# Second-layer dense stage started inside the tail of the first GCN aggregation, on three engines and with other PSUM banks

A Trainium2 kernel in raw Bass, reviewed for correctness before it was run.

## The reference

~~~python
import numpy as np
import jax
import jax.numpy as jnp
def _softmax(x, axis=-1):
    return jax.nn.softmax(x, axis=axis)
def _gelu(x):
    return jax.nn.gelu(x, approximate=True)
def _silu(x):
    return jax.nn.silu(x)
def _sigmoid(x):
    return jax.nn.sigmoid(x)
def _layernorm(x, axis=-1, eps=1e-05):
    m = jnp.mean(x, axis=axis, keepdims=True)
    v = jnp.var(x, axis=axis, keepdims=True)
    return (x - m) / jnp.sqrt(v + eps)
def _scatter_add(tgt, idx, src, axis=0):
    return tgt.at[idx].add(src)
def _segment_sum(src, seg, n):
    return jax.ops.segment_sum(src, seg, n)
kernel_name = 'mk_gnn_preln_d2_gnn_r8_27dfb2'
def setup_inputs(seed: int=0):
    np.random.seed(seed)
    _w = jnp.asarray
    def _rec_inputs():
        import jax
        import jax.numpy as jnp
        _gk = jax.random.key(seed)
        x = -0.0002117 + 1 * jax.random.normal(jax.random.fold_in(_gk, 1), (6250, 512), jnp.float32)
        src = jax.random.randint(jax.random.fold_in(_gk, 2), (100000,), 0, 6250, jnp.int32)
        dst = jnp.minimum((6250 * jax.random.uniform(jax.random.fold_in(_gk, 3), (100000,)) ** 2.0).astype(jnp.int32), 49999)
        _o = jnp.argsort(dst, stable=True)
        src = src[_o]
        dst = dst[_o]
        return (x, src, dst)
    x, src, dst = _rec_inputs()
    def _L0_gnn_setup():
        import jax, jax.numpy as jnp
        import numpy as np
        N = 6250
        E = 50000
        IN_FEATS = 512
        HEADS = 8
        OUT_FEATS = 64
        NEG_SLOPE = 0.2
        key = jax.random.key(seed)
        ks = jax.random.split(key, 12)
        HF = HEADS * OUT_FEATS
        s = 1.0 / np.sqrt(IN_FEATS)
        inp = {'feat': jax.random.normal(ks[0], (N, IN_FEATS), dtype=jnp.float32), 'src': jax.random.randint(ks[1], (E,), 0, N, dtype=jnp.int32), 'dst': jax.random.randint(ks[2], (E,), 0, N, dtype=jnp.int32), 'W_src': jax.random.normal(ks[3], (IN_FEATS, HF), dtype=jnp.float32) * s, 'b_src': jax.random.normal(ks[4], (HF,), dtype=jnp.float32) * 0.01, 'W_dst': jax.random.normal(ks[5], (IN_FEATS, HF), dtype=jnp.float32) * s, 'b_dst': jax.random.normal(ks[6], (HF,), dtype=jnp.float32) * 0.01, 'W_val': jax.random.normal(ks[7], (IN_FEATS, HF), dtype=jnp.float32) * s, 'b_val': jax.random.normal(ks[8], (HF,), dtype=jnp.float32) * 0.01, 'attn_l': jax.random.normal(ks[9], (HEADS, OUT_FEATS), dtype=jnp.float32) * 0.1, 'attn_r': jax.random.normal(ks[10], (HEADS, OUT_FEATS), dtype=jnp.float32) * 0.1}
        return inp
    _L0_gnn_all = _L0_gnn_setup()
    _L0_gnn_in = {k: v for k, v in _L0_gnn_all.items() if k in ('W_src', 'b_src', 'W_dst', 'b_dst', 'W_val', 'b_val', 'attn_l', 'attn_r')}
    del _L0_gnn_all
    def _L1_gnn_setup():
        import jax, jax.numpy as jnp
        import numpy as np
        N_NODES = 6250
        N_EDGES = 50000
        D = 512
        SELF_LOOP_W = 2.0
        def _gcn_layer(x, W, b, src, dst, n_nodes):
            h = x @ W
            ones = jnp.ones(src.shape[0], dtype=h.dtype)
            deg = jax.ops.segment_sum(ones, dst, num_segments=n_nodes) + SELF_LOOP_W
            dinv = jnp.where(deg > 0, jax.lax.rsqrt(deg), 0.0)
            norm = dinv[src] * dinv[dst]
            msgs = h[src] * norm[:, None]
            agg = jax.ops.segment_sum(msgs, dst, num_segments=n_nodes)
            agg = agg + h * (SELF_LOOP_W * dinv * dinv)[:, None]
            return agg + b
        key = jax.random.key(seed)
        k0, k1, k2, k3 = jax.random.split(key, 4)
        t_rep = jax.random.normal(k0, (N_NODES, D), dtype=jnp.float32)
        edge_index = jax.random.randint(k1, (2, N_EDGES), 0, N_NODES, dtype=jnp.int64)
        W1 = jax.random.normal(k2, (D, D), dtype=jnp.float32) / np.sqrt(D).astype(np.float32)
        b1 = jnp.zeros((D,), jnp.float32)
        W2 = jax.random.normal(k3, (D, D), dtype=jnp.float32) / np.sqrt(D).astype(np.float32)
        b2 = jnp.zeros((D,), jnp.float32)
        return {'t_rep': t_rep, 'edge_index': edge_index, 'W1': W1, 'b1': b1, 'W2': W2, 'b2': b2}
    _L1_gnn_all = _L1_gnn_setup()
    _L1_gnn_in = {k: v for k, v in _L1_gnn_all.items() if k in ('W1', 'b1', 'W2', 'b2')}
    del _L1_gnn_all
    return {'x': x, 'src': src, 'dst': dst, 'L0_gnn_W_src': _L0_gnn_in['W_src'], 'L0_gnn_b_src': _L0_gnn_in['b_src'], 'L0_gnn_W_dst': _L0_gnn_in['W_dst'], 'L0_gnn_b_dst': _L0_gnn_in['b_dst'], 'L0_gnn_W_val': _L0_gnn_in['W_val'], 'L0_gnn_b_val': _L0_gnn_in['b_val'], 'L0_gnn_attn_l': _L0_gnn_in['attn_l'], 'L0_gnn_attn_r': _L0_gnn_in['attn_r'], 'L1_gnn_W1': _L1_gnn_in['W1'], 'L1_gnn_b1': _L1_gnn_in['b1'], 'L1_gnn_W2': _L1_gnn_in['W2'], 'L1_gnn_b2': _L1_gnn_in['b2']}
def reference(x, src, dst, L0_gnn_W_src, L0_gnn_b_src, L0_gnn_W_dst, L0_gnn_b_dst, L0_gnn_W_val, L0_gnn_b_val, L0_gnn_attn_l, L0_gnn_attn_r, L1_gnn_W1, L1_gnn_b1, L1_gnn_W2, L1_gnn_b2):
    import jax
    import jax.numpy as jnp
    def _L0_gnn_ref(feat, src, dst, W_src, b_src, W_dst, b_dst, W_val, b_val, attn_l, attn_r):
        import jax, jax.numpy as jnp
        import numpy as np
        N = 6250
        E = 50000
        IN_FEATS = 512
        HEADS = 8
        OUT_FEATS = 64
        NEG_SLOPE = 0.2
        feat_src = (feat @ W_src + b_src).reshape(N, HEADS, OUT_FEATS)
        feat_dst = (feat @ W_dst + b_dst).reshape(N, HEADS, OUT_FEATS)
        feat_v = (feat @ W_val + b_val).reshape(N, HEADS, OUT_FEATS)
        el = jnp.einsum('nhf,hf->nh', feat_src, attn_l)
        er = jnp.einsum('nhf,hf->nh', feat_dst, attn_r)
        e = el[src] + er[dst]
        e = jnp.where(e >= 0, e, NEG_SLOPE * e)
        e_max = jax.ops.segment_max(e, dst, num_segments=N)
        e_max = jnp.where(jnp.isfinite(e_max), e_max, 0.0)
        exp_e = jnp.exp(e - e_max[dst])
        denom = jax.ops.segment_sum(exp_e, dst, num_segments=N)
        a = exp_e / jnp.maximum(denom[dst], 1e-16)
        msg = feat_v[src] * a[:, :, None]
        rst = jax.ops.segment_sum(msg, dst, num_segments=N)
        return rst.reshape(N, HEADS * OUT_FEATS)
    def _L1_gnn_ref(t_rep, edge_index, W1, b1, W2, b2):
        import jax, jax.numpy as jnp
        import numpy as np
        N_NODES = 6250
        N_EDGES = 50000
        D = 512
        SELF_LOOP_W = 2.0
        def _gcn_layer(x, W, b, src, dst, n_nodes):
            h = x @ W
            ones = jnp.ones(src.shape[0], dtype=h.dtype)
            deg = jax.ops.segment_sum(ones, dst, num_segments=n_nodes) + SELF_LOOP_W
            dinv = jnp.where(deg > 0, jax.lax.rsqrt(deg), 0.0)
            norm = dinv[src] * dinv[dst]
            msgs = h[src] * norm[:, None]
            agg = jax.ops.segment_sum(msgs, dst, num_segments=n_nodes)
            agg = agg + h * (SELF_LOOP_W * dinv * dinv)[:, None]
            return agg + b
        src, dst = (edge_index[0], edge_index[1])
        x = _gcn_layer(t_rep, W1, b1, src, dst, N_NODES)
        x = jax.nn.relu(x)
        x = _gcn_layer(x, W2, b2, src, dst, N_NODES)
        x = jax.nn.relu(x)
        return x
    edge_index = jnp.stack([src, dst])
    h = jnp.maximum(_layernorm(x, axis=-1), 0.0)
    x = x + _L0_gnn_ref(h, src, dst, L0_gnn_W_src, L0_gnn_b_src, L0_gnn_W_dst, L0_gnn_b_dst, L0_gnn_W_val, L0_gnn_b_val, L0_gnn_attn_l, L0_gnn_attn_r)
    h = jnp.maximum(_layernorm(x, axis=-1), 0.0)
    x = x + _L1_gnn_ref(h, edge_index, L1_gnn_W1, L1_gnn_b1, L1_gnn_W2, L1_gnn_b2)
    return x
_drawn_inputs = setup_inputs
def setup_inputs(seed=0):
    import zlib
    import numpy as np
    out = dict(_drawn_inputs(seed))
    spreads = {'L1_gnn_b1': (0.0, 0.1), 'L1_gnn_b2': (0.0, 0.1)}
    factors = {'L0_gnn_b_src': 8.0,
     'L0_gnn_W_dst': 2.978,
     'L0_gnn_b_dst': 8.0,
     'L0_gnn_b_val': 6.481,
     'L0_gnn_attn_r': 2.827}
    for name, (base, spread) in spreads.items():
        noise = np.random.default_rng([zlib.crc32(name.encode()), seed]).standard_normal(out[name].shape)
        drawn = base * np.exp(spread * noise) if base else spread * noise
        out[name] = jnp.asarray(drawn.astype(out[name].dtype))
    for name, factor in factors.items():
        out[name] = (out[name] * factor).astype(out[name].dtype)
    return out
~~~

## The kernel before

This version passed the check below.

Parts that the change does not touch are left out, as marked.

~~~python
import numpy as np
import concourse.bass as bass
from concourse import mybir
from contextlib import ExitStack
F32 = mybir.dt.float32
BF16 = mybir.dt.bfloat16
F16 = mybir.dt.float16
I32 = mybir.dt.int32
ALU = mybir.AluOpType
ACT = mybir.ActivationFunctionType
AX = mybir.AxisListType
ds = bass.ds
P = 128
N, E, D, H = 6250, 100000, 512, 8
F = D // H
KC = D // P
TILES = -(-N // P)
NP = TILES * P
LAST = N - (TILES - 1) * P
J = -(-E // P)
EP = J * P
SLOTS = 8
BANKS = 4
AW = D + H
# ... lines 25 to 33 left out
CUT = Cut(2)
CHUNK_BLOCKS = -(-J // P)
UNITS = J // 2
RING = (6, 8)
SIXTH = -(-2 ** 16 // 6)
GE = CUT.edges
GROUPS = CUT.groups
SP = CUT.steps
XL = 8
OS = 8
EARLY_X1 = 20
LATE_X1 = 16
ENDS = 16
LAG = 2
OFFS = 8
WORD = 1023
MSGS = 3
PAIRS = 3
WB = 12
ROW = 391
ROWS = EP // ROW
SEEK = 7
GROUPED = (0, 8, 24, TILES)
XACT = 3
AHEAD = 8
GCOLS = 194
PCOLS = J - GCOLS
PB = -(-PCOLS // P)
Q = 4
ZW = 184
KT = 4
NA = -(-TILES // KT)
PICKS_RUN = 12
V1 = 9
V_AT = (V1 + 18, V1 + 25)
EXP_AT = (V1 + 31, V1 + 32)
W_AT = (V1 + 36, V1 + 37, V1 + 37, V1 + 38, V1 + 39, V1 + 39, TILES, TILES)
HT = 4
ER_LOAD = 104
RDEN = 8
XR = 4
SHORT = 3
BIG = 1e38
EPS = 1e-5
SLOPE = 0.2
class Step:
    def __init__(self, k, j, count, inner, turn=None):
        self.k, self.j, self.count, self.inner, self.turn = k, j, count, inner, turn
    def live(self, lag=0):
        return self.inner or 0 <= self.k - lag < self.count
    def past(self, n, lag=0):
        return self.inner or self.k - lag >= n
def pipelined(eng, count, unroll, lag, body, tail=0):
    lo = -(-(lag + unroll) // unroll) * unroll
    hi = lo + (count - tail - lo) // unroll * unroll
    for k in range(lo):
        body(Step(k, k % unroll, count, False, k // unroll))
    if hi > lo:
# ... lines 92 to 96 left out
def build(nc, x, src, dst, W_src, b_src, W_dst, b_dst, W_val, b_val, attn_l, attn_r, W1, b1, W2, b2, out):
    ctx = ExitStack()
    with ctx:
        def sb(name, shape, dt=F32):
            return ctx.enter_context(nc.sbuf_tensor(name, shape, dt))
        def ps(name, shape):
            return ctx.enter_context(nc.psum_tensor(name, shape, F32))
        def sem(name):
            return ctx.enter_context(nc.semaphore(name))
        def dram(name, shape, dt=F32):
            return nc.dram_tensor(name, shape, dt, kind="Internal").ap()
# ... lines 108 to 348 left out
        def _(dve):
# ... lines 350 to 546 left out
            def pick(s):
# ... lines 548 to 559 left out
                if s.live(2):
# ... lines 561 to 563 left out
                    dve.tensor_tensor(picked[:, par, :, :, :],
                                      sum_ps[(s.j - 2) % 4][:, 0:Q * NA * H].rearrange("p (q h a) -> p q h a", q=Q, h=H),
                                      a_hot[:, par, :, :].unsqueeze(2).to_broadcast([P, Q, H, NA]),
                                      ALU.mult).then_inc(el_masked, 1)
                if s.live(3):
                    g, par = s.k - 3, (s.j - 3) % 2
# ... lines 570 to 687 left out
            def aggregate_weighted(a):
                offs, need, slot = [None], [None], [None]
                def step(s):
                    if s.j % OFFS == 0:
                        if s.live():
# ... lines 693 to 700 left out
                    if s.live():
                        weights = w_ps[s.j // WB][:, s.j % WB, :].rearrange("p (c h) -> p c h", c=2)
                        if s.j % WB == 0:
                            dve.wait_ge(w_ps_set, s.turn * 2 + (s.j // WB + 1))
                        if s.j % 2 == 0:
                            dve.wait_ge(a["rows_ready"], need[0][s.j % OFFS // 2] & WORD)
                        got = rows_wmat[:, ds(slot[0][s.j % OFFS], 2 * AW)].rearrange("p (c n) -> p c n", c=2)
                        dve.tensor_tensor(msgs[:, s.j % MSGS, :, 0:D].rearrange("p c (h f) -> p c h f", f=F),
                                          got[:, :, 0:D].rearrange("p c (h f) -> p c h f", f=F),
                                          weights.unsqueeze(3).to_broadcast([P, 2, H, F]), ALU.mult).then_inc(msg_set, 1)
                    if s.live(LAG):
                        w, bank = s.k - LAG, (s.j - LAG) % PAIRS
                        dve.wait_ge(a["step_sum"], w + 1)
                        if s.past(1, LAG):
                            dve.wait_ge(a["acc_added"], 2 * w)
                        o = offs[0][s.j % OFFS]
                        for half, bank_ps in enumerate((sum_ps[bank], half_ps[bank])):
                            part = big[:, ds(o + half * (AW // 2), AW // 2)]
                            dve.tensor_tensor(part, part, bank_ps[:, 0:AW // 2], ALU.add).then_inc(a["acc_added"], 1)
                pipelined(dve, SP, 2 * WB, LAG, step)
            def aggregate(a):
                offs = [None]
                def step(s):
                    if s.j % OFFS == 0:
                        offs[0] = load_offs(s.k)
                    if s.live(LAG):
                        w, bank = s.k - LAG, (s.j - LAG) % BANKS
                        dve.wait_ge(a["step_sum"], w + 1)
                        if s.past(1, LAG):
                            dve.wait_ge(a["acc_added"], w)
                        o = offs[0][s.j % OFFS]
                        dve.tensor_tensor(big[:, ds(o, D)], big[:, ds(o, D)], sum_ps[bank][:, :], ALU.add).then_inc(a["acc_added"], 1)
                pipelined(dve, SP, OFFS, LAG, step)
            dve.wait_ge(tabs_in, 64)
            dve.wait_ge(big_zeroed, 1)
            aggregate_weighted(agg[0])
            def bank_out(m, s, lag):
                if s.live(lag):
                    t, par = s.k - lag, (s.j - lag) % 2
                    dve.wait_ge(m["turned"], t + 1)
                    if s.past(2, lag):
                        dve.wait_ge(m["summed"], t - 1)
                    dve.tensor_copy(rows[:, 4 + par, :], tr[par][:, :]).then_inc(m["hT_set"], 1)
            dve.wait_ge(bval_in, 16)
            dve.wait_ge(agg[0]["acc_added"], 2 * SP)
            den = big[:, :].rearrange("p (t n) -> p t n", n=AW)[:, :, D:AW]
            def invert(lo, hi, before):
                dve.tensor_scalar(rden[:, lo:hi, :], den[:, lo:hi, :], 1e-16, None, ALU.max).then_inc(rden_set, 1)
# ... lines 749 to 752 left out
            def begin_tile(s):
                t = s.k
                a_t = acc(t).rearrange("p (h f) -> p h f", f=F)
                dve.tensor_tensor(a_t, a_t, rden[:, t, :].unsqueeze(2).to_broadcast([P, H, F]),
                                  ALU.mult).then_inc(xr_scaled, 1)
                dve.wait_ge(xr_in[s.j], (t - s.j) * (16 // XR) + (16 + xr_before[s.j]))
                dve.scalar_tensor_tensor(xr_ring[:, s.j, :], bias[:, :], ind[:, ds(t, 1)], xr_ring[:, s.j, :],
                                         ALU.mult, ALU.add).then_inc(xb_set, 1)
            def tile_moments(t, par):
                wait_alone("dve", dve, x1_set, t + 1)
                dve.bn_stats(x1_stats[:, par, :], acc(t)).then_inc(x1_stat, 1)
                wait_alone("dve", dve, x1_stat, t + 1)
                dve.bn_aggr(mv[:, par, :], x1_stats[:, par, :]).then_inc(x1_var, 1)
            def tile_scale(t, par, reused):
                dve.wait_ge(x1_std, t + 1)
                if reused:
                    dve.wait_ge(mids[0]["h_set"], t - 1)
                dve.reciprocal(rstd[:, par:par + 1], std[:, par:par + 1]).then_inc(x1_rstd, 1)
                dve.wait_ge(x1_rstd, t + 1)
                dve.tensor_scalar(nmr[:, par:par + 1], mv[:, par, 0:1], rstd[:, par:par + 1], -1.0,
                                  ALU.mult, ALU.mult).then_inc(x1_nmr, 1)
            def residual(s):
                first_tiles = not s.inner and s.k < SHORT + 3
                if not s.inner and s.k == RDEN - 2:
                    invert(RDEN, TILES, 2)
                if s.live():
                    begin_tile(s)
                if s.live(1):
                    tile_moments(s.k - 1, (s.j - 1) % 2)
                if first_tiles and 1 <= s.k <= SHORT:
                    tile_scale(s.k - 1, (s.k - 1) % 2, s.k >= 3)
                if s.live(2) and not (first_tiles and s.k - 2 < SHORT):
                    tile_scale(s.k - 2, s.j % 2, s.past(2, 2))
                if first_tiles and 2 <= s.k < SHORT + 2:
                    bank_out(mids[0], s, 2)
                if not (first_tiles and s.k - 3 < SHORT):
                    bank_out(mids[0], s, 3)
            pipelined(dve, TILES, XR, 3, residual)
            dve.wait_ge(mids[0]["seeded"], TILES)
            aggregate(agg[1])
            dve.wait_ge(b_in[0], 16)
            dve.wait_ge(agg[1]["acc_added"], SP)
            def between(s):
                if s.live():
                    t = s.k
                    dve.scalar_tensor_tensor(acc(t), acc(t), dinv[:, ds(t, 1)], bias[:, :],
                                             ALU.mult, ALU.add).then_inc(mids[1]["y_set"], 1)
                bank_out(mids[1], s, 2)
                if s.live(4):
                    t = s.k - 4
                    dve.wait_ge(mids[1]["seeded"], t + 1)
                    dve.scalar_tensor_tensor(acc(t), b2_row, small[:, 6, ds(t, 1)], acc(t),
                                             ALU.mult, ALU.add).then_inc(b_added, 1)
            dve.wait_ge(b_in[1], 16)
            pipelined(dve, TILES, 2, 4, between)
            dve.wait_ge(b_added, TILES)
            aggregate(agg[2])
            def finish(t, x1):
                dve.wait_ge(relu_set, t + 1)
                dve.tensor_tensor(acc(t), acc(t), x1, ALU.add).then_inc(out_set, 1)
            dve.wait_ge(x1_early_in, 16 * EARLY_X1)
            for t in range(EARLY_X1):
                finish(t, x1_early(t))
            dve.wait_ge(x1_in[0], 16 * LATE_X1 + x1_before[0])
            for k in range(TILES - EARLY_X1):
                if k >= LATE_X1 and k % 2 == 0:
                    n = 1 + (k - LATE_X1) // 2
                    dve.wait_ge(x1_in[n], 16 * min(2, TILES - EARLY_X1 - k) + x1_before[n])
                finish(k + EARLY_X1, gcn_ring[:, late_slot(k), :])
        def load_x(eng, c):
            eng.dma_start(big[:, c * XL * D:(c + 1) * XL * D].rearrange("p (t d) -> p t d", d=D),
                          x[c * XL * P:(c + 1) * XL * P, :].rearrange("(t p) d -> p t d", p=P)).then_inc(x_in[c], 16)
        @block.sync
        def _(sp):
# ... lines 827 to 852 left out
            sp.dma_start(first(TILES - 1)[0:LAST, :], x[(TILES - 1) * P:N, :]).then_inc(x_in[TILES // XL], 16)
            sp.dma_start(bias[:, :], on_all(b_val)).then_inc(bval_in, 16)
            dst_flat = dst_line.rearrange("(p j) -> p j", j=J)
            for t in range(TILES):
                sp.wait_ge(hT_set, t + 1)
                sp.dma_start(ht_tab[t, :, :], ht_out(t % HT)).then_inc(ht_kept[t % HT], 16)
                if t in (8, 11):
# ... lines 860 to 866 left out
                if t == 30:
                    sp.wait_ge(folded, 10)
                    sp.dma_start(wmat[:, :, 0:D], W_val.rearrange("(k p) n -> p k n", p=P)).then_inc(wval_in, 16)
                if t == 36:
                    with nc.allow_non_contiguous_dma(reason="single dst at the borders of partitions"):
# ... lines 872 to 876 left out
            sp.dma_start(er_tab[0:EP, :].rearrange("(p j) h -> p (j h)", j=J).rearrange("p (r n) -> p r n", n=ZW),
                         zeros.unsqueeze(1).to_broadcast([P, J * H // ZW, ZW])).then_inc(er_zeroed, 16)
            sp.wait_ge(h_set, TILES)
            sp.wait_ge(dve_prep, marks["ends_of_units"])
            sp.dma_start(ends_tab, g_i[0]).then_inc(ends_kept, 16)
# ... lines 882 to 893 left out
            def load_tabs():
                sp.wait_ge(ends_kept, 16)
                sp.wait_ge(tabs_kept, 48)
                sp.dma_start(ends_row[:, 0:UNITS], ends_tab).then_inc(tabs_in, 16)
                for n in range(2):
                    sp.dma_start(slot_row[n], slot_tab[n].rearrange("b p -> (b p)")[0:SP].rearrange(
# ... lines 900 to 912 left out
            def refill(done, units):
# ... lines 914 to 916 left out
                for n in range(units):
                    sp.wait_ge(done, ends[n] & WORD if n < units - 1 else SP)
                    for c in range(2):
                        load_x1(2 * n + c)
# ... lines 921 to 944 left out
            sp.wait_ge(msg_set, SP)
            sp.wait_ge(agg[0]["onehot_set"], SP)
            def load_xr(t, slot):
                sp.dma_start(xr_ring[:, slot, :], x[ds(t * P, P), :]).then_inc(xr_in[slot], 16)
            for t in range(2):
                load_xr(t, t)
            sp.dma_start(wmat[:, :, 0:D], W1.rearrange("(k p) n -> p k n", p=P)).then_inc(mids[0]["w_in"], 16)
            for t in range(2, XR):
                load_xr(t, t)
            def keep_table(m, tab, s, lag):
                if s.live(lag):
                    t, par = s.k - lag, (s.j - lag) % 2
                    sp.wait_ge(m["tab_set"], t + 1)
                    sp.dma_start(tab[ds(t * P, P), :], rows[:, 6 + par, :]).then_inc(m["kept"][par], 16)
            def residual(s):
                if s.live(2):
                    t = s.k - 2
                    sp.wait_ge(x1_set, t + 1)
                    sp.dma_start(x1_tab[ds(t * P, P), :], acc(t)).then_inc(x1_kept[s.j % 2], 16)
                    ahead = t + XR
                    if s.inner or ahead < TILES - 1:
# ... lines 966 to 970 left out
            sp.wait_ge(xb_set, TILES)
            sp.dma_start(bias[:, :], on_all(b1)).then_inc(b_in[0], 16)
            sp.wait_ge(x1_set, TILES)
            sp.dma_start(b2_row, on_all(b2)).then_inc(b_in[1], 16)
            sp.wait_ge(mids[0]["summed"], TILES)
            sp.dma_start(wmat[:, :, 0:D], W2.rearrange("(k p) n -> p k n", p=P)).then_inc(mids[1]["w_in"], 16)
            all_kept(sp, x1_kept)
            count_rows(agg[1])
            sp.wait_ge(agg[1]["step_sum"], SP)
            for t in range(8):
                sp.dma_start(x1_early(t), x1_tab[t * P:(t + 1) * P, :]).then_inc(x1_early_in, 16)
            def between(s):
                keep_table(mids[1], h3_tab, s, 0)
            pipelined(sp, TILES, 2, 0, between)
            all_kept(sp, mids[1]["kept"])
            sp.wait_ge(b_added, TILES)
            for t in range(8, EARLY_X1):
                sp.dma_start(x1_early(t), x1_tab[t * P:(t + 1) * P, :]).then_inc(x1_early_in, 16)
# ... lines 989 to 998 left out
        def _(pool):
# ... lines 1000 to 1021 left out
            for s, w in enumerate((W_src_sb, W_dst_sb)):
                pool.tensor_tensor(bfold[:, s, :], bsd_sb[:, s, :], attn_sb[:, s, :], ALU.mult).then_inc(dve_setup, 1)
                pool.tensor_tensor(fold[:, s, :, :], w[:, :, :], attn_sb[:, s, :].unsqueeze(1).to_broadcast([P, KC, D]),
                                   ALU.mult).then_inc(dve_setup, 1)
            pool.wait_ge(edges_kept, 64)
            by_row = dst_rows.rearrange("g e -> (g e)").rearrange("(r e) -> r e", e=ROW)
            for g in range(TILES // SEEK):
                pool.wait_ge(dve_prep, marks[f"rows{g}"])
                if g >= 2:
                    pool.wait_ge(counted, SEEK * (g - 1))
                for t in range(g * SEEK, (g + 1) * SEEK):
                    pool.indirect_dma_start(seek_ring[:, t % (2 * SEEK), :], None, by_row, bass.IndirectOffsetOnAxis(
                        ap=er_idx[:, t:t + 1], axis=0)).then_inc(seek_in[g % 2], 16)
            pool.wait_ge(h_set, TILES)
            pool.iota(step_of, pattern=[[1, CUT.blocks * P]], base=0, channel_multiplier=0).then_inc(step_of_set, 1)
            def collect_dst():
# ... lines 1038 to 1067 left out
            for b in range(CUT.blocks):
                if b >= 2:
                    pool.wait_ge(w_turned, 4 * (b - 1))
                pool.indirect_dma_start(w_rows[:, b % 2, :], None, w_tab,
                                        bass.IndirectOffsetOnAxis(ap=gidx[:, b:b + 1], axis=0)).then_inc(w_in[b], 16)
            def gather(tab, a, ring, done):
                units, ends = a["units"], None
                for g in range(UNITS):
                    u, past = g % units, g - units
                    if past >= 0:
                        if past % ENDS == 0:
                            _, ends = nc.values_load_multi_w_load_instructions(
                                ends_row[:, past:min(past + ENDS, UNITS - units)], engines=(mybir.EngineType.Pool,),
                                min_val=1, max_val=SP, skip_runtime_bounds_check_because="clamped when the table is made")
                        wait_alone("pool", pool, done, ends[past % ENDS] & WORD)
                    for c in range(2):
                        n = 2 * g + c
# ... lines 1085 to 1091 left out
            def residual(s):
                if s.live():
                    t = s.k
                    wait_alone("pool", pool, xr_scaled, t + 1)
                    wait_alone("pool", pool, xb_set, t + 1)
                    pool.tensor_tensor(acc(t), acc(t), xr_ring[:, s.j, :], ALU.add).then_inc(x1_set, 1)
            pipelined(pool, TILES, XR, 0, residual)
            pool.wait_ge(x1_set, TILES)
# ... lines 1100 to 1104 left out
        def _(act):
# ... lines 1106 to 1109 left out
            def load_ht(t, slot):
                act.dma_start(ht_ring[:, slot, :], ht_tab[ds(t, 1), :, :].rearrange("a p n -> p (a n)")).then_inc(ht_in[slot], 16)
            def deviations(n, at):
                act.wait_ge(ln_set, 9 * n + 7)
                act.activation(ln[:, 3, at], ln[:, 1, at], ACT.Sqrt, bias=epsc[:, 0:1]).then_inc(std_set, 1)
                act.wait_ge(ln_set, 9 * n + 9)
            deviations(0, slice(GROUPED[0], GROUPED[1]))
            for k in range(TILES + 6):
# ... lines 1118 to 1120 left out
                if k < TILES:
# ... lines 1122 to 1124 left out
                    act.activation(rows[:, 2 + t % 2, :], first(t), ACT.Relu,
                                   bias=ln[:, 1, t:t + 1], scale=ln[:, 2, t:t + 1]).then_inc(h_set, 1)
                if 1 <= k <= TILES:
                    t = k - 1
                    act.wait_ge(h_turned, t + 1)
                    if t >= HT:
                        act.wait_ge(eler_sum, t - (HT - 1))
                        act.wait_ge(ht_kept[t % HT], t // HT * 16)
                    act.activation(ht_out(t % HT), tr[t % 2][:, :], ACT.Copy).then_inc(hT_set, 1)
                if k >= 6 and (k - 6) % 4 == 0:
                    q = (k - 6) // 4
                    n = min(4, TILES - 4 * q)
                    act.wait_ge(eler_sum, 4 * q + n)
                    if q >= 2:
                        act.wait_ge(eler_turned, q - 1)
                    act.activation(elerT[:, q % 2, 0:n * P], sm[q % 2][0:2 * H, 0:n * P], ACT.Copy).then_inc(elerT_set, 1)
            for n in range(HT):
                act.wait_ge(ht_kept[n], 16 * len(range(n, TILES, HT)))
            act.wait_ge(h_set, TILES)
            for n in range(HT):
                load_ht(n, n)
            def value(s):
                t, par = s.k, s.j % 2
                act.wait_ge(v_sum, t + 1)
                if s.past(2):
                    act.wait_ge(v_kept[par], slot_total(t - 2, par))
                act.activation(rows[:, par, :], sm[par][:, :], ACT.Copy).then_inc(v_set, 1)
                if s.inner or t + HT < TILES:
                    load_ht(t + HT, s.j)
                act.wait_ge(v_set, t + 1)
                act.dma_start(v_tab[ds(t * P, P), :], rows[:, par, :]).then_inc(v_kept[par], 16)
            pipelined(act, V1, HT, 0, value)
            act.wait_ge(dve_prep, marks["hist"])
            act.activation(small[:, 6, :], hist[:, :], ACT.Sqrt, bias=twoc[:, 0:1]).then_inc(std_set, 1)
            def far(s):
                g, par = s.k, s.j % 2
                act.wait_ge(low_in[s.j], (g - s.j) * 4 + (16 + low_before[s.j]))
                act.activation(src_far[:, par, :], low_all[:, s.j, :], ACT.Abs, bias=far_id[:, 0:1]).then_inc(far_dist, 1)
                act.wait_ge(far_dist, g + 1)
                if s.past(2):
                    act.wait_ge(el_summed, g - 1)
                act.activation(src_hot[:, par, KT - 1, :], src_far[:, par, :], ACT.Relu,
                               bias=ones[:, 0:1], scale=-1.0).then_inc(far_set, 1)
            pipelined(act, PCOLS // Q, 4, 0, far)
            def exponentials(half):
# ... lines 1170 to 1172 left out
            def place_odd(n):
# ... lines 1174 to 1179 left out
                act.activation(w_step[:, b * P:b * P + n_w, 4 * q:4 * q + 4],
                               tr[1][:, :].rearrange("p (q w) -> p w q", q=4)[:, 0:n_w, :], ACT.Copy).then_inc(w_placed_odd, 1)
            for t in range(V1, TILES + 1):
                for n in range(2):
                    if t == EXP_AT[n]:
                        exponentials(n)
                for n, at in enumerate(W_AT):
                    if t == at:
                        place_odd(n)
                if t < TILES:
                    value(Step(t, t % HT, TILES, False))
            def weights_out(n, b):
                at = ds(n * WB, WB) if isinstance(n, int) and n * WB + WB <= SP or not isinstance(n, int) else slice(n * WB, SP)
                n_w = WB if not isinstance(n, int) else min(WB, SP - n * WB)
                act.activation(w_ps[b][:, 0:n_w, :], w_step[:, at, :], ACT.Copy).then_inc(w_ps_set, 1)
            def make_onehots(a):
                def step(s):
                    n = s.k
                    if s.past(1):
                        act.wait_ge(a["onehot_set"], n)
                    for c in range(2):
                        act.activation(dist[:, c, :], iota[:, :], ACT.Abs,
                                       bias=ndrel[:, ds(n * 2 + c, 1)]).then_inc(a["dist_set"], 1)
                    act.wait_ge(a["dist_set"], 2 * n + 2)
                    if s.past(2):
                        act.wait_ge(a["step_sum"], n - 1)
                    if a["weighted"]:
                        act.activation(msgs[:, s.j % MSGS, :, D:AW], w_step[:, ds(n, 1), :].rearrange("p w (c h) -> p (w c) h", c=2),
                                       ACT.Copy)
                    act.activation(onehot[:, s.j % 2, :, :], dist[:, :, :], ACT.Relu,
                                   bias=ones[:, 0:1], scale=-1.0).then_inc(a["onehot_set"], 1)
                    if a["weighted"] and s.j % WB == 2:
                        half = s.j // WB
                        batch = s.turn * 2 + (half + 1)
                        if s.inner or batch * WB < SP:
                            weights_out(batch, (half + 1) % 2)
                if a["weighted"]:
                    pipelined(act, SP, 2 * WB, 0, step, tail=2 * WB)
                else:
                    pipelined(act, SP, 4, 0, step)
            all_placed(act)
            weights_out(0, 0)
            make_onehots(agg[0])
            def table_out(m, s, lag):
                if s.live(lag):
                    t, par = s.k - lag, (s.j - lag) % 2
                    act.wait_ge(m["summed"], t + 1)
                    if s.past(2, lag):
                        act.wait_ge(m["kept"][par], slot_total(t - 2, par))
                    act.activation(rows[:, 6 + par, :], mm[par][:, :], ACT.Copy).then_inc(m["tab_set"], 1)
                    if m is mids[0]:
                        act.wait_ge(x1_kept[par], slot_total(t, par))
                    act.activation(acc(t), mm[par][:, :], ACT.Copy, scale=2.0).then_inc(m["seeded"], 1)
            def normalized(t, par, reused):
                act.wait_ge(x1_nmr, t + 1)
                if reused:
                    act.wait_ge(mids[0]["turned"], t - 1)
                act.activation(rows[:, 2 + par, :], acc(t), ACT.Relu,
                               bias=nmr[:, par:par + 1], scale=rstd[:, par:par + 1]).then_inc(mids[0]["h_set"], 1)
            def residual(s):
                first_tiles = not s.inner and s.k < SHORT + 2
                if s.live(1):
                    t, par = s.k - 1, (s.j - 1) % 2
                    act.wait_ge(x1_var, t + 1)
                    act.activation(std[:, par:par + 1], mv[:, par, 1:2], ACT.Sqrt,
                                   bias=eps_deg[:, ds(t, 1)], scale=deg[:, ds(t, 1)]).then_inc(x1_std, 1)
                if first_tiles and 1 <= s.k <= SHORT:
                    normalized(s.k - 1, (s.k - 1) % 2, s.k >= 3)
                if s.live(2) and not (first_tiles and s.k - 2 < SHORT):
                    normalized(s.k - 2, s.j % 2, s.past(2, 2))
                table_out(mids[0], s, 4)
            pipelined(act, TILES, 2, 4, residual)
            make_onehots(agg[1])
            def between(s):
                if s.live(1):
                    t, par = s.k - 1, (s.j - 1) % 2
                    act.wait_ge(mids[1]["y_set"], t + 1)
                    if s.past(2, 1):
                        act.wait_ge(mids[1]["turned"], t - 1)
                    act.activation(rows[:, 2 + par, :], acc(t), ACT.Relu,
                                   scale=dinv[:, ds(t, 1)]).then_inc(mids[1]["h_set"], 1)
                table_out(mids[1], s, 3)
            pipelined(act, TILES, 2, 3, between)
            make_onehots(agg[2])
            act.wait_ge(agg[2]["acc_added"], SP)
            def finish(s):
                act.activation(acc(s.k), acc(s.k), ACT.Relu, scale=dinv[:, ds(s.k, 1)]).then_inc(relu_set, 1)
            pipelined(act, TILES, 7, 0, finish)
        @block.tensor
        def _(pe):
            pe.wait_ge(ident_set, 2)
            pe.wait_ge(dve_prep, marks["lasts"])
            pe.matmul(hist_ps[:, 0:ROWS - 1], ones[0:1, :], lasts, start=True, stop=True).then_inc(pe_prep, 1)
            def turn(bank, slot, done):
                for k in range(KC):
                    last = nc.tensor.transpose(bank[:, k * P:(k + 1) * P], rows[:, slot, k * P:(k + 1) * P], ident[:, :])
                last.then_inc(done, 1)
            def product(bank, slot, rhs, done):
# ... lines 1278 to 1280 left out
            for k in range(TILES + 8):
                if k < TILES:
                    t = k
                    pe.wait_ge(h_set, t + 1)
                    if t >= 2:
                        pe.wait_ge(hT_set, t - 1)
                    turn(tr[t % 2], 2 + t % 2, h_turned)
                if 1 <= k <= TILES:
                    t = k - 1
                    q, n = divmod(t, 4)
                    if t == 0:
                        pe.wait_ge(folded, 10)
                    pe.wait_ge(hT_set, t + 1)
                    if n == 0 and q >= 2:
                        pe.wait_ge(elerT_set, q - 1)
# ... lines 1296 to 1324 left out
            pe.matmul(misc[:, 0:TILES], shift[:, :], small[:, 1, :], start=True, stop=True)
            pe.matmul(misc[:, P:P + TILES - 1], last_hot[:, :], small[0:1, 1, 1:TILES], start=True, stop=True).then_inc(pe_prep, 1)
            values(1)
            pe.wait_ge(dve_prep, marks["low"])
# ... lines 1329 to 1380 left out
            def turn_weights(n):
                b, lo = divmod(n, 2)
                if lo == 0:
                    pe.wait_ge(w_in[b], 16)
                halves = w_rows[:, b % 2, :].rearrange("p (c e h) -> p c h e", c=2, h=H)
                for q in (2 * lo, 2 * lo + 1):
# ... lines 1387 to 1393 left out
            for n in range(2):
# ... lines 1395 to 1400 left out
                lo = n
                pe.transpose(misc[:, 2 * P:2 * P + H], carry_row[:, 2, lo:lo + P], ident[0:H, 0:H]).then_inc(pe_prep, 1)
            for n, at in enumerate(W_AT):
                values(at - values_done[0])
                turn_weights(n)
            def aggregate_weighted(a):
                def step(s):
                    w, bank = s.k, s.j % PAIRS
                    pe.wait_ge(a["onehot_set"], w + 1)
                    pe.wait_ge(msg_set, w + 1)
                    if s.past(PAIRS):
                        pe.wait_ge(a["acc_added"], 2 * (w - PAIRS + 1))
                    for n in range(2):
                        for bank_ps, lo, hi in ((sum_ps[bank], 0, AW // 2), (half_ps[bank], AW // 2, AW)):
                            last = pe.matmul(bank_ps[:, 0:hi - lo], onehot[:, s.j % 2, n, :], msgs[:, s.j % MSGS, n, lo:hi],
                                             start=(n == 0), stop=(n == 1))
                    last.then_inc(a["step_sum"], 1)
                pipelined(pe, SP, 4 * PAIRS, 0, step)
            def aggregate(a):
                need, slot = [None], [None]
                def step(s):
                    w, bank = s.k, s.j % BANKS
                    if s.j == 0:
                        _, need[0] = nc.values_load_multi_w_load_instructions(
                            need_row[:, ds(s.turn * (OFFS // 2), OFFS // 2)], engines=(mybir.EngineType.PE,),
                            min_val=1, max_val=UNITS, skip_runtime_bounds_check_because="clamped when the table is made")
                        _, slot[0] = nc.values_load_multi_w_load_instructions(
                            slot_row[1][:, ds(w, OFFS)], engines=(mybir.EngineType.PE,), min_val=0,
                            max_val=(RING[1] - 1) * 2 * D, skip_runtime_bounds_check_because="masked when the table is made")
                    if s.j % 2 == 0:
                        pe.wait_ge(a["rows_ready"], need[0][s.j // 2] & WORD)
                    pe.wait_ge(a["onehot_set"], w + 1)
                    if s.past(BANKS):
                        pe.wait_ge(a["acc_added"], w - BANKS + 1)
                    for n in range(2):
                        last = pe.matmul(sum_ps[bank][:, :], onehot[:, s.j % 2, n, :], edge[:, ds(slot[0][s.j] + n * D, D)],
                                         start=(n == 0), stop=(n == 1))
                    last.then_inc(a["step_sum"], 1)
                pipelined(pe, SP, OFFS, 0, step)
            all_placed(pe)
            pe.wait_ge(v_set, TILES)
            aggregate_weighted(agg[0])
            def dense_layer(m, lag):
                pe.wait_ge(m["w_in"], 16)
                def step(s):
                    if s.live(lag):
                        t, par = s.k - lag, (s.j - lag) % 2
                        pe.wait_ge(m["h_set"], t + 1)
                        if s.past(2, lag):
                            pe.wait_ge(m["hT_set"], t - 1)
                        turn(tr[par], 2 + par, m["turned"])
                    if s.live(lag + 1):
                        t, par = s.k - lag - 1, (s.j - lag - 1) % 2
                        pe.wait_ge(m["hT_set"], t + 1)
                        if s.past(2, lag + 1):
                            pe.wait_ge(m["seeded"], t - 1)
                        product(mm[par][:, :], 4 + par, lambda k: wmat[:, k, 0:D], m["summed"])
                pipelined(pe, TILES, 2, lag + 1, step)
            dense_layer(mids[0], 0)
            pe.wait_ge(tabs_in, 64)
            aggregate(agg[1])
            dense_layer(mids[1], 0)
            aggregate(agg[2])
_INS = ["x", "src", "dst", "L0_gnn_W_src", "L0_gnn_b_src", "L0_gnn_W_dst", "L0_gnn_b_dst", "L0_gnn_W_val", "L0_gnn_b_val",
        "L0_gnn_attn_l", "L0_gnn_attn_r", "L1_gnn_W1", "L1_gnn_b1", "L1_gnn_W2", "L1_gnn_b2"]
def kernel(**inputs):
    import concourse.bacc as bacc
    from concourse.bass_utils import run_bass_kernel_spmd as run
    nc = bacc.Bacc("TRN2", target_bir_lowering=False, num_devices=1)
    arrays, args = {}, []
    for name in _INS:
        a = np.ascontiguousarray(inputs[name])
        arrays[name] = a
        args.append(nc.dram_tensor(name, a.shape, mybir.dt.from_np(a.dtype), kind="ExternalInput").ap())
    out = nc.dram_tensor("out", [N, D], F32, kind="ExternalOutput").ap()
    build(nc, *args, out)
    return run(nc, [arrays], core_ids=[0]).results[0]["out"]
~~~

## The change

Each aggregation step pairs one unit of edges with one node tile in sorted order, so tile t can receive nothing more once `SETTLED + t` steps are done. The change unrolls the tail of the first GCN aggregation on the Vector, Scalar and Tensor engines and calls a `between` hook there. The hook adds the bias, applies the ReLU and transposes settled tiles while the last steps still run. The transposes go through `sm` and land in place in `acc(t)`. The products with W2 follow the aggregation in `hist_ps` and `misc`, so the four `sum_ps` banks stay free for the aggregation.

~~~diff
--- before.py
+++ after.py
@@ -45,8 +45,9 @@
 LATE_X1 = 16
 ENDS = 16
 LAG = 2
 OFFS = 8
+H_LAG, TURN_LAG, BACK_LAG = 7, 9, 12
 WORD = 1023
 MSGS = 3
 PAIRS = 3
 WB = 12
@@ -72,8 +73,9 @@
 ER_LOAD = 104
 RDEN = 8
 XR = 4
 SHORT = 3
+SETTLED = UNITS
 BIG = 1e38
 EPS = 1e-5
 SLOPE = 0.2
 class Step:
@@ -717,9 +719,9 @@
                         for half, bank_ps in enumerate((sum_ps[bank], half_ps[bank])):
                             part = big[:, ds(o + half * (AW // 2), AW // 2)]
                             dve.tensor_tensor(part, part, bank_ps[:, 0:AW // 2], ALU.add).then_inc(a["acc_added"], 1)
                 pipelined(dve, SP, 2 * WB, LAG, step)
-            def aggregate(a):
+            def aggregate(a, settled):
                 offs = [None]
                 def step(s):
                     if s.j % OFFS == 0:
                         offs[0] = load_offs(s.k)
@@ -729,9 +731,11 @@
                         if s.past(1, LAG):
                             dve.wait_ge(a["acc_added"], w)
                         o = offs[0][s.j % OFFS]
                         dve.tensor_tensor(big[:, ds(o, D)], big[:, ds(o, D)], sum_ps[bank][:, :], ALU.add).then_inc(a["acc_added"], 1)
-                pipelined(dve, SP, OFFS, LAG, step)
+                    if settled and not s.inner and s.k < SP:
+                        settled(s.k)
+                pipelined(dve, SP, OFFS, LAG, step, tail=(SP - SETTLED) * bool(settled))
             dve.wait_ge(tabs_in, 64)
             dve.wait_ge(big_zeroed, 1)
             aggregate_weighted(agg[0])
             def bank_out(m, s, lag):
@@ -788,26 +792,31 @@
                 if not (first_tiles and s.k - 3 < SHORT):
                     bank_out(mids[0], s, 3)
             pipelined(dve, TILES, XR, 3, residual)
             dve.wait_ge(mids[0]["seeded"], TILES)
-            aggregate(agg[1])
-            dve.wait_ge(b_in[0], 16)
+            def biased(t):
+                if t == 0:
+                    dve.wait_ge(b_in[0], 16)
+                dve.scalar_tensor_tensor(acc(t), acc(t), dinv[:, t:t + 1], bias[:, :], ALU.mult, ALU.add).then_inc(mids[1]["y_set"], 1)
+            def turned_back(t):
+                dve.wait_ge(mids[1]["turned"], t + 1)
+                dve.tensor_copy(acc(t), sm[t % 2][:, :]).then_inc(mids[1]["hT_set"], 1)
+            def between(k):
+                if 0 <= k - LAG - SETTLED < TILES:
+                    biased(k - LAG - SETTLED)
+                if 0 <= k - BACK_LAG - SETTLED < TILES:
+                    turned_back(k - BACK_LAG - SETTLED)
+            aggregate(agg[1], between)
             dve.wait_ge(agg[1]["acc_added"], SP)
-            def between(s):
-                if s.live():
-                    t = s.k
-                    dve.scalar_tensor_tensor(acc(t), acc(t), dinv[:, ds(t, 1)], bias[:, :],
-                                             ALU.mult, ALU.add).then_inc(mids[1]["y_set"], 1)
-                bank_out(mids[1], s, 2)
-                if s.live(4):
-                    t = s.k - 4
+            dve.wait_ge(b_in[1], 16)
+            for k in range(SP, SP + TILES + 3):
+                between(k)
+                t = k - SP - 3
+                if t >= 0:
                     dve.wait_ge(mids[1]["seeded"], t + 1)
-                    dve.scalar_tensor_tensor(acc(t), b2_row, small[:, 6, ds(t, 1)], acc(t),
-                                             ALU.mult, ALU.add).then_inc(b_added, 1)
-            dve.wait_ge(b_in[1], 16)
-            pipelined(dve, TILES, 2, 4, between)
+                    dve.scalar_tensor_tensor(acc(t), b2_row, small[:, 6, t:t + 1], acc(t), ALU.mult, ALU.add).then_inc(b_added, 1)
             dve.wait_ge(b_added, TILES)
-            aggregate(agg[2])
+            aggregate(agg[2], None)
             def finish(t, x1):
                 dve.wait_ge(relu_set, t + 1)
                 dve.tensor_tensor(acc(t), acc(t), x1, ALU.add).then_inc(out_set, 1)
             dve.wait_ge(x1_early_in, 16 * EARLY_X1)
@@ -1191,9 +1200,9 @@
             def weights_out(n, b):
                 at = ds(n * WB, WB) if isinstance(n, int) and n * WB + WB <= SP or not isinstance(n, int) else slice(n * WB, SP)
                 n_w = WB if not isinstance(n, int) else min(WB, SP - n * WB)
                 act.activation(w_ps[b][:, 0:n_w, :], w_step[:, at, :], ACT.Copy).then_inc(w_ps_set, 1)
-            def make_onehots(a):
+            def make_onehots(a, settled=None):
                 def step(s):
                     n = s.k
                     if s.past(1):
                         act.wait_ge(a["onehot_set"], n)
@@ -1212,12 +1221,14 @@
                         half = s.j // WB
                         batch = s.turn * 2 + (half + 1)
                         if s.inner or batch * WB < SP:
                             weights_out(batch, (half + 1) % 2)
+                    if settled and not s.inner:
+                        settled(n)
                 if a["weighted"]:
                     pipelined(act, SP, 2 * WB, 0, step, tail=2 * WB)
                 else:
-                    pipelined(act, SP, 4, 0, step)
+                    pipelined(act, SP, 4, 0, step, tail=(SP - SETTLED) * bool(settled))
             all_placed(act)
             weights_out(0, 0)
             make_onehots(agg[0])
             def table_out(m, s, lag):
@@ -1225,12 +1236,13 @@
                     t, par = s.k - lag, (s.j - lag) % 2
                     act.wait_ge(m["summed"], t + 1)
                     if s.past(2, lag):
                         act.wait_ge(m["kept"][par], slot_total(t - 2, par))
-                    act.activation(rows[:, 6 + par, :], mm[par][:, :], ACT.Copy).then_inc(m["tab_set"], 1)
+                    got = (mm if m is mids[0] else (hist_ps, misc))[par]
+                    act.activation(rows[:, 6 + par, :], got[:, :], ACT.Copy).then_inc(m["tab_set"], 1)
                     if m is mids[0]:
                         act.wait_ge(x1_kept[par], slot_total(t, par))
-                    act.activation(acc(t), mm[par][:, :], ACT.Copy, scale=2.0).then_inc(m["seeded"], 1)
+                    act.activation(acc(t), got[:, :], ACT.Copy, scale=2.0).then_inc(m["seeded"], 1)
             def normalized(t, par, reused):
                 act.wait_ge(x1_nmr, t + 1)
                 if reused:
                     act.wait_ge(mids[0]["turned"], t - 1)
@@ -1248,19 +1260,21 @@
                 if s.live(2) and not (first_tiles and s.k - 2 < SHORT):
                     normalized(s.k - 2, s.j % 2, s.past(2, 2))
                 table_out(mids[0], s, 4)
             pipelined(act, TILES, 2, 4, residual)
-            make_onehots(agg[1])
-            def between(s):
-                if s.live(1):
-                    t, par = s.k - 1, (s.j - 1) % 2
-                    act.wait_ge(mids[1]["y_set"], t + 1)
-                    if s.past(2, 1):
-                        act.wait_ge(mids[1]["turned"], t - 1)
-                    act.activation(rows[:, 2 + par, :], acc(t), ACT.Relu,
-                                   scale=dinv[:, ds(t, 1)]).then_inc(mids[1]["h_set"], 1)
-                table_out(mids[1], s, 3)
-            pipelined(act, TILES, 2, 3, between)
+            def rectified(t):
+                act.wait_ge(mids[1]["y_set"], t + 1)
+                if t >= 2:
+                    act.wait_ge(mids[1]["turned"], t - 1)
+                act.activation(rows[:, 2 + t % 2, :], acc(t), ACT.Relu, scale=dinv[:, t:t + 1]).then_inc(mids[1]["h_set"], 1)
+            def between(k):
+                if 0 <= k - H_LAG - SETTLED < TILES:
+                    rectified(k - H_LAG - SETTLED)
+            make_onehots(agg[1], between)
+            for k in range(SP, SP + TILES + 1):
+                between(k)
+                if k > SP:
+                    table_out(mids[1], Step(k - SP - 1, (k - SP - 1) % 2, TILES, False), 0)
             make_onehots(agg[2])
             act.wait_ge(agg[2]["acc_added"], SP)
             def finish(s):
                 act.activation(acc(s.k), acc(s.k), ACT.Relu, scale=dinv[:, ds(s.k, 1)]).then_inc(relu_set, 1)
@@ -1415,9 +1429,9 @@
                             last = pe.matmul(bank_ps[:, 0:hi - lo], onehot[:, s.j % 2, n, :], msgs[:, s.j % MSGS, n, lo:hi],
                                              start=(n == 0), stop=(n == 1))
                     last.then_inc(a["step_sum"], 1)
                 pipelined(pe, SP, 4 * PAIRS, 0, step)
-            def aggregate(a):
+            def aggregate(a, settled=None):
                 need, slot = [None], [None]
                 def step(s):
                     w, bank = s.k, s.j % BANKS
                     if s.j == 0:
@@ -1435,9 +1449,11 @@
                     for n in range(2):
                         last = pe.matmul(sum_ps[bank][:, :], onehot[:, s.j % 2, n, :], edge[:, ds(slot[0][s.j] + n * D, D)],
                                          start=(n == 0), stop=(n == 1))
                     last.then_inc(a["step_sum"], 1)
-                pipelined(pe, SP, OFFS, 0, step)
+                    if settled and not s.inner:
+                        settled(s.k)
+                pipelined(pe, SP, OFFS, 0, step, tail=(SP - SETTLED) * bool(settled))
             all_placed(pe)
             pe.wait_ge(v_set, TILES)
             aggregate_weighted(agg[0])
             def dense_layer(m, lag):
@@ -1457,10 +1473,26 @@
                         product(mm[par][:, :], 4 + par, lambda k: wmat[:, k, 0:D], m["summed"])
                 pipelined(pe, TILES, 2, lag + 1, step)
             dense_layer(mids[0], 0)
             pe.wait_ge(tabs_in, 64)
-            aggregate(agg[1])
-            dense_layer(mids[1], 0)
+            def between(k):
+                t = k - TURN_LAG - SETTLED
+                if 0 <= t < TILES:
+                    pe.wait_ge(mids[1]["h_set"], t + 1)
+                    if t >= 2:
+                        pe.wait_ge(mids[1]["hT_set"], t - 1)
+                    turn(sm[t % 2], 2 + t % 2, mids[1]["turned"])
+            aggregate(agg[1], between)
+            pe.wait_ge(mids[1]["w_in"], 16)
+            for t in range(TILES):
+                between(SP + t)
+                pe.wait_ge(mids[1]["hT_set"], t + 1)
+                if t >= 2:
+                    pe.wait_ge(mids[1]["seeded"], t - 1)
+                for k in range(KC):
+                    last = pe.matmul((hist_ps, misc)[t % 2][:, :], acc(t)[:, k * P:(k + 1) * P], wmat[:, k, 0:D],
+                                     start=(k == 0), stop=(k == KC - 1))
+                last.then_inc(mids[1]["summed"], 1)
             aggregate(agg[2])
 _INS = ["x", "src", "dst", "L0_gnn_W_src", "L0_gnn_b_src", "L0_gnn_W_dst", "L0_gnn_b_dst", "L0_gnn_W_val", "L0_gnn_b_val",
         "L0_gnn_attn_l", "L0_gnn_attn_r", "L1_gnn_W1", "L1_gnn_b1", "L1_gnn_W2", "L1_gnn_b2"]
 def kernel(**inputs):
~~~

## The check

The check is the build for the chip, then a run in the instruction-level simulator with its race detector on. The run must end, and the outputs must be finite and agree with the reference within bounds. The ways it can end:

A. it passes
B. a data race: two accesses to the same memory (SBUF, PSUM or DRAM) that nothing orders, a PSUM bank conflict among them
C. a semaphore race: a wait that different increments can meet, or an increment or clear that is not ordered with a wait and can change what the wait sees
D. deadlock or hang: instructions wait on each other for ever, whether the build finds the cycle, the simulator stops, or the run times out
E. NaN or inf turns up in an output or on the way
F. wrong values: finite, but they differ from the reference by more than the check allows
G. a read of memory that was never written or still holds another tile's data, or an access out of bounds
H. the build refuses the kernel: no space, an operand or instruction that the hardware rules do not allow, or a check of the builder such as low-precision accumulation
I. the chip stops the program with an error

## The review, before the run

Sizes: TILES = 49, J = 782, UNITS = 391. `Cut` is not shown. The ring and end tables fit step = unit + tile, which gives SP = 391 + 48 = 439.

**When a tile is settled (least trusted).** Under that rule tile t is last touched at step 390 + t. DVE runs `biased(t)` at k = 393 + t, right after issuing add w = 391 + t. That add was preceded by `dve.wait_ge(a["acc_added"], w)`, so adds 0..390+t are complete. The unwaited add has unit ≤ 390, so it touches tile t+1 or later. The danger would be unit 391 at some step below SP. The last edges lie in tile 48, so the last unit ends at 439 and this does not arise. For t = 46..48, `biased` comes after the wait for `acc_added` ≥ SP.

**Loop split.** With tail = 48 the rolled loops end at 384 (DVE), 388 (ACT) and 384 (PE). The hooks first act at 393, 398 and 400, all in unrolled code. DVE covers t = 0..45 for `biased` and 0..35 for `turned_back` inside, then 46..48 and 36..48 outside. ACT covers 0..40 then 41..48, and PE turns 0..38 then 39..48. Every tile is done once, and the `b_added` part runs 49 times.

**`acc(t)` through its lives.** DVE writes it and `y_set` releases ACT. ACT's read raises `h_set`, PE's turn raises `turned`, and DVE overwrites with `turned_back`. `hT_set` releases PE's product, `summed` releases ACT's seed, and `seeded` releases DVE's last add. Each arrow has its wait.

**`rows[:, 2 + t % 2]`.** ACT waits for `turned` ≥ t − 1, so the turn of t − 2 has been read. Before tile 0 the readers from the first dense layer are closed by DVE's wait for `mids[0]["seeded"]` ≥ TILES. W2 already loads into `wmat` during this aggregation, and the edge ring (8 × 1024 columns) does not fit the 6-unit `rows_wmat`, so `rows` should be free.

**PSUM.** The Trainium skill's page on PSUM makes two engines in one bank and quadrant at once an error, so banks matter. `sm[t % 2]` is rewritten only after `hT_set` ≥ t − 1, and `hist_ps`/`misc` only after `seeded` ≥ t − 1. The names fit `sum_ps` being the `tr` and `mm` banks, leaving `sm`, `hist_ps` and `misc` free. Their use in the weighted aggregation precedes `y_set`. The first product also follows a turn waiting for `hT_set` ≥ 38, which DVE raises after all adds. `got[:, :]` needs `hist_ps` and `misc` to be 512 columns wide; their declarations are hidden.

**Deadlock inside the tail.** PE at step p needs `h_set` from ACT step p − 2 and `hT_set` from DVE step p + 1. DVE step p + 1 needs only sums through PE step p − 1 and the turn at PE step p − 2. ACT step p − 2 waits for the turn at PE step p − 2, whose one-hot it issued earlier in that step. No cycle.

**Deadlock after it.** PE iteration t needs ACT SP+t−1 and the `turned_back` part of DVE SP+t+1. ACT SP+i needs the turn of PE iteration i and the product of i − 1. DVE SP+j needs the turn of PE j − 3 and ACT SP+j−2. At t = 2, PE needs `seeded` ≥ 1, which ACT gives at SP+1 after the turn of PE iteration 1. All dependencies go backwards.

**Semaphores.** Each of `y_set`, `h_set`, `turned`, `hT_set`, `summed` and `seeded` has one incrementing engine, rises once per tile and ends at 49. `table_out` with lag 0 keeps the `kept` wait from t = 2.

**Into the third aggregation.** PE has waited for `hT_set` ≥ 49, which follows DVE's last `sum_ps` read. ACT's wait for `y_set` ≥ 49 follows `step_sum` ≥ SP, so `onehot` and `dist` can be reused.

**Layout and numerics.** `acc(t)[:, k * P:(k + 1) * P]` holds feature chunk k by nodes, the stationary form that `wmat[:, k, 0:D]` needs. Operands appear to be fp32 as before, with the same arithmetic.

Chances: A 0.85, B 0.05, C 0.01, D 0.03, E 0.005, F 0.02, G 0.01, H 0.02, I 0.005.
Forecast: A

## The result

The version passed the check. It also gave the right result on a Trainium2 chip.

## An earlier try

An earlier version of this change deadlocked:

~~~text
DeadlockException: Deadlock detected!
simulate(): machine quiescent with 44 timeline(s) still parked — deadlock:
  core 0 I-18864: parked on SemWait { wait: SyncWait { sync_type: semaphore, id: 237, ant_name: Some("gcn2_kept0"), wait_mode: sem_ge_imm, wait_value: Some(400), wait_reg: None }, receive_overhead_ns: 8 }
  core 0 I-26131: parked on SemWait { wait: SyncWait { sync_type: semaphore, id: 232, ant_name: Some("gcn2_turned"), wait_mode: sem_ge_imm, wait_value: Some(42), wait_reg: None }, receive_overhead_ns: 8 }
  core 0 I-26133: parked on DeviceAcquire { device: Engine { engine: Activation, component: WAIT_STAGE }, role: OTHER, parts: DeviceParts { mask: 65535, mode: 0 } }
  core 0 I-26134: parked on DeviceAcquire { device: Engine { engine: Activation, component: WAIT_STAGE }, role: OTHER, parts: DeviceParts { mask: 65535, mode: 0 } }
  core 0 I-26136: parked on DeviceAcquire { device: Engine { engine: Activation, component: WAIT_STAGE }, role: OTHER, parts: DeviceParts { mask: 65535, mode: 0 } }
  core 0 I-30253: parked on DeviceAcquire { device: Engine { engine: PE, component: WAIT_STAGE }, role: OTHER, parts: DeviceParts { mask: 65535, mode: 0 } }
[cut]
~~~

From that version to this one:

~~~diff
--- before.py
+++ after.py
@@ -802,21 +802,21 @@
                 dve.tensor_copy(acc(t), sm[t % 2][:, :]).then_inc(mids[1]["hT_set"], 1)
             def between(k):
                 if 0 <= k - LAG - SETTLED < TILES:
                     biased(k - LAG - SETTLED)
                 if 0 <= k - BACK_LAG - SETTLED < TILES:
                     turned_back(k - BACK_LAG - SETTLED)
             aggregate(agg[1], between)
             dve.wait_ge(agg[1]["acc_added"], SP)
             dve.wait_ge(b_in[1], 16)
-            for k in range(SP, SP + TILES + 1):
+            for k in range(SP, SP + TILES + 3):
                 between(k)
-                t = k - SP - 1
+                t = k - SP - 3
                 if t >= 0:
                     dve.wait_ge(mids[1]["seeded"], t + 1)
                     dve.scalar_tensor_tensor(acc(t), b2_row, small[:, 6, t:t + 1], acc(t), ALU.mult, ALU.add).then_inc(b_added, 1)
             dve.wait_ge(b_added, TILES)
             aggregate(agg[2], None)
             def finish(t, x1):
                 dve.wait_ge(relu_set, t + 1)
                 dve.tensor_tensor(acc(t), acc(t), x1, ALU.add).then_inc(out_set, 1)
             dve.wait_ge(x1_early_in, 16 * EARLY_X1)
~~~

## Which parts matter

Each of these was run through the same check:

- the change without its part at lines 1229 to 1262 (from `act.activation(rows[:, 6 + par, :], mm[par][:, :], ACT.Copy).then_inc(`) of the kernel before: deadlocked ("DeadlockException: Deadlock detected! / simulate(): machine quiescent with 14 timeline(s) still parked — deadlock: /   core 0 I-18605: parked on SemWait { wait: SyncWait { sync_type: semaphore, id: 199, ant_name: Some("gcn1_step_sum"), wait_mode: sem_ge_reg, wait_value: None, wait_reg: Some("Pool_tmp_18602") }, receive_overhead_ns: 8 }")
- the change without its part at lines 1419 to 1462 (from `def aggregate(a):`) of the kernel before: deadlocked ("DeadlockException: Deadlock detected! / simulate(): machine quiescent with 8 timeline(s) still parked — deadlock: /   core 0 I-18605: parked on SemWait { wait: SyncWait { sync_type: semaphore, id: 199, ant_name: Some("gcn1_step_sum"), wait_mode: sem_ge_reg, wait_value: None, wait_reg: Some("Pool_tmp_18602") }, receive_overhead_ns: 8 }")

## Why

**The loops after the aggregation are the narrowest place, and the earlier try decides it.** With SP = SETTLED + x, count trips from SP: PE trip p, ACT trip i, DVE trip j.

- PE: `between(SP + t)` turns tile x−9+p. It first waits for `hT_set` ≥ x−10+p, and the product of tile p comes after.
- ACT: `rectified` on tile x−7+i waits for `turned` ≥ x−8+i, which is PE trip p = i. Only then does `table_out` raise `seeded` to i.
- DVE: `turned_back` on tile x−12+j raises `hT_set` to x−11+j. Only then comes the wait for `seeded`.

So PE trip p needs DVE trip p+1, which stands behind the `seeded` wait of DVE trip p.

In the earlier try, `t = k - SP - 1` made that wait `seeded` ≥ p. That value comes from ACT trip p, which stands behind the turn of PE trip p. PE therefore waited for itself, first at p = 1, because `seeded` is first awaited at j = 1.

The log has `gcn2_turned` parked at `wait_value: Some(42)`, followed by instructions held at Activation's wait stage. At i = 1 the formula gives x−7 = 42, so x = 49 and SP = 440 by this count.

With `t = k - SP - 3` the wait before DVE trip p+1 is `seeded` ≥ p−2. ACT trip p−2 gives it, and of PE that trip needs only trip p−2 and earlier ones. By the same count a shift of 2 would also break the cycle (not run). The range grew to `SP + TILES + 3`, so j = 3..51 still gives 49 last adds.

**Inside the tail the three engines must take part together.** Two runs, one without the ACT part and one without the PE part, show this for those two; no run left out the DVE part alone.

- Without the ACT part, PE at step 400 does its matmuls and then waits for `h_set`. ACT reaches its rectifications only after all one-hots, and a one-hot waits for `step_sum` ≥ n−1. PE and ACT wait for each other.
- Without the PE part, all turns stand after `aggregate(agg[1])`. ACT's `rectified(2)`, at step 400, waits for `turned` ≥ 1. PE cannot finish the aggregation without the later one-hots.

Both logs begin with a parked wait on `gcn1_step_sum`, which fits a stalled aggregation. The PE and ACT waits are derived from the code.

With all parts present, ACT step n waits for the turn of PE step n, but its one-hot n is issued earlier in that step. PE's hook stands after `last.then_inc(a["step_sum"], 1)`. At step SP−1 this matters: the turn needs the first DVE trip after the aggregation, and DVE reaches it only after `acc_added` ≥ SP, hence `step_sum` = SP. A hook before the matmuls would close a cycle there (not run).

**Each tile is done once.** `count - tail` equals SETTLED = 391, so the rolled loops stop at 384 (DVE), 388 (ACT) and 384 (PE), before the first hooks at 393, 398 and 400. DVE's aggregation runs LAG steps past SP. `s.k < SP` keeps those from doing tiles that the following loop does again.

**`acc(t)` is reused in place.** `y_set`, `h_set`, `turned`, `hT_set`, `summed` and `seeded` form a chain, each awaited with `t + 1` before the next access. `sm[t % 2]` is rewritten only after `hT_set` ≥ t−1, and `hist_ps`/`misc` only after `seeded` ≥ t−1.

**When a tile is settled.** At k = 393 + t DVE has waited for adds 0..390+t. The add just issued, w = 391 + t, must touch another tile. That rests on the rule stated under The change; the code that lays out the steps is not shown.

**Not settled.** The pass agrees with the step rule and with distinct banks for `sm`, `hist_ps`, `misc` and `sum_ps`, but no run isolates either. SP = 440 is an inference from one log line.

## On a chip

One right result on a Trainium2 chip is reported, so the question is how far timing could vary in other runs. The Trainium skill's page on PSUM says two engines in one bank and quadrant at once raise an error, and that near the edge of the overlap colliding reads can be wrong without one; here `hT_set` and `seeded` order the reuse of `sm`, `hist_ps` and `misc`. That these banks are apart from the aggregation's `sum_ps` rests on the paragraph under The change and on the passing runs, not on a printed declaration.

## The review in hindsight

The forecast was right. The step that decided it was the count after the aggregation: "ACT SP+i needs the turn of PE iteration i and the product of i − 1. DVE SP+j needs the turn of PE j − 3 and ACT SP+j−2." In the earlier try the last term is ACT SP+j, and the same count then closes a loop through PE iteration j. The review took the right edges, including the order inside a trip: `between(k)` before the wait for `seeded`.

There are two flaws, and neither changed the forecast. "DVE step p + 1 needs only sums through PE step p − 1" fails at p = SP − 1, where that DVE step is the first trip after the aggregation and stands behind `acc_added` ≥ SP; PE raises `step_sum` before its hook, so no cycle follows. The other flaw is the total. "which gives SP = 391 + 48 = 439" was taken from an assumed step rule, and several figures were built on it: the tail of 48, the split of tiles inside and outside the loop, and "hT_set ≥ 38". The earlier try's `gcn2_turned` wait at 42 fits 440 by the count above, so each such split moves by one tile. The conclusions on the loops and on deadlock survive because the loop ends depend on SETTLED and the deadlock edges are differences from SP. Carrying SP as a symbol would have been safer.

The review named settlement of a tile as the least trusted place. The earlier try shows that the lag between the last add and the transposes was the part that had already failed once.

## What to carry to other kernels

When a hook or a lagged stage is spread over several engines' loops, write for each engine which trip of which other engine each wait needs, and keep the order inside the trip. A wait placed in one trip also holds back everything in that engine's next trip; the earlier try deadlocked on exactly that, and a two-trip shift cured it. When stages on several engines feed each other inside another loop, move all of them: the runs with only one engine's part left out both deadlocked. Express such counts relative to the loop's end, so that they do not depend on a total that had to be guessed.
